# Self-loop term of both graph-convolution layers moved from a TensorE identity matmul to the Vector engine

A Trainium2 kernel in raw Bass, reviewed for correctness before it was run.

## The reference

~~~python
import numpy as np
import jax
import jax.numpy as jnp
def _softmax(x, axis=-1):
    return jax.nn.softmax(x, axis=axis)
def _gelu(x):
    return jax.nn.gelu(x, approximate=True)
def _silu(x):
    return jax.nn.silu(x)
def _sigmoid(x):
    return jax.nn.sigmoid(x)
def _layernorm(x, axis=-1, eps=1e-05):
    m = jnp.mean(x, axis=axis, keepdims=True)
    v = jnp.var(x, axis=axis, keepdims=True)
    return (x - m) / jnp.sqrt(v + eps)
def _scatter_add(tgt, idx, src, axis=0):
    return tgt.at[idx].add(src)
def _segment_sum(src, seg, n):
    return jax.ops.segment_sum(src, seg, n)
kernel_name = 'mk_gps_d1_gnn_r8_fda3bc'
def setup_inputs(seed: int=0):
    np.random.seed(seed)
    _w = jnp.asarray
    def _rec_inputs():
        import jax
        import jax.numpy as jnp
        _gk = jax.random.key(seed)
        x = -0.000124 + 1 * jax.random.normal(jax.random.fold_in(_gk, 1), (6250, 256), jnp.float32)
        src = jax.random.randint(jax.random.fold_in(_gk, 2), (200000,), 0, 6250, jnp.int32)
        dst = jax.random.randint(jax.random.fold_in(_gk, 3), (200000,), 0, 6250, jnp.int32)
        _o = jnp.argsort(dst, stable=True)
        src = src[_o]
        dst = dst[_o]
        edge_weight = jax.random.uniform(jax.random.fold_in(_gk, 12), (200000,), jnp.float32, 0.0, 0.999999)
        return (x, src, dst, edge_weight)
    x, src, dst, edge_weight = _rec_inputs()
    def _L0_gnn_setup():
        import jax, jax.numpy as jnp
        import numpy as np
        N_NODES = 18870
        N_EDGES = 150000
        DIM = 256
        EPS = 1e-05
        def _layer_norm(x, g, b):
            mu = jnp.mean(x, axis=-1, keepdims=True)
            var = jnp.mean(jnp.square(x - mu), axis=-1, keepdims=True)
            return (x - mu) * jax.lax.rsqrt(var + EPS) * g + b
        def _gcn_conv(x, edge_index, edge_weight, W, b):
            n = x.shape[0]
            row, col = (edge_index[0], edge_index[1])
            loop = jnp.arange(n, dtype=row.dtype)
            row = jnp.concatenate([row, loop])
            col = jnp.concatenate([col, loop])
            ew = jnp.concatenate([edge_weight, jnp.ones((n,), dtype=x.dtype)])
            deg = jax.ops.segment_sum(ew, col, num_segments=n)
            dis = jnp.where(deg > 0, jax.lax.rsqrt(jnp.where(deg > 0, deg, 1.0)), 0.0)
            norm = dis[row] * ew * dis[col]
            h = x @ W.T
            msg = h[row] * norm[:, None]
            out = jax.ops.segment_sum(msg, col, num_segments=n)
            return out + b
        def _block(x, edge_index, edge_weight, g, bln, W, b):
            h = _layer_norm(x, g, bln)
            h = _gcn_conv(h, edge_index, edge_weight, W, b)
            h = jax.nn.relu(h)
            return x + h
        key = jax.random.key(seed)
        ks = jax.random.split(key, 8)
        s = 0.05
        return {'x': jax.random.normal(ks[0], (N_NODES, DIM), dtype=jnp.float32), 'edge_index': jax.random.randint(ks[1], (2, N_EDGES), 0, N_NODES, dtype=jnp.int64) if jax.config.jax_enable_x64 else jax.random.randint(ks[1], (2, N_EDGES), 0, N_NODES).astype(jnp.int32), 'edge_weight': jax.random.uniform(ks[2], (N_EDGES,), dtype=jnp.float32), 'ln6_g': jnp.ones((DIM,), jnp.float32), 'ln6_b': jnp.zeros((DIM,), jnp.float32), 'W6': jax.random.normal(ks[3], (DIM, DIM), jnp.float32) * s, 'b6': jnp.zeros((DIM,), jnp.float32), 'ln7_g': jnp.ones((DIM,), jnp.float32), 'ln7_b': jnp.zeros((DIM,), jnp.float32), 'W7': jax.random.normal(ks[4], (DIM, DIM), jnp.float32) * s, 'b7': jnp.zeros((DIM,), jnp.float32), 'Wp': jax.random.normal(ks[5], (DIM, DIM), jnp.float32) * s, 'bp': jnp.zeros((DIM,), jnp.float32)}
    _L0_gnn_all = _L0_gnn_setup()
    _L0_gnn_in = {k: v for k, v in _L0_gnn_all.items() if k in ('ln6_g', 'ln6_b', 'W6', 'b6', 'ln7_g', 'ln7_b', 'W7', 'b7', 'Wp', 'bp')}
    del _L0_gnn_all
    def _L0_mix_setup():
        import jax, jax.numpy as jnp
        import numpy as np
        NHEAD = 8
        ATT_EPS = 1e-06
        LN_EPS = 1e-05
        def _layernorm(x, g, b):
            mu = jnp.mean(x, axis=-1, keepdims=True)
            var = jnp.mean(jnp.square(x - mu), axis=-1, keepdims=True)
            return (x - mu) * jax.lax.rsqrt(var + LN_EPS) * g + b
        key = jax.random.key(seed)
        ks = jax.random.split(key, 7)
        N, L, C = (4, 2048, 256)
        s = 1.0 / np.sqrt(C)
        return {'x': jax.random.normal(ks[0], (N, L, C), jnp.float32), 'Wq': jax.random.normal(ks[1], (C, C), jnp.float32) * s, 'Wk': jax.random.normal(ks[2], (C, C), jnp.float32) * s, 'Wv': jax.random.normal(ks[3], (C, C), jnp.float32) * s, 'Wm': jax.random.normal(ks[4], (C, C), jnp.float32) * s, 'W1': jax.random.normal(ks[5], (2 * C, 2 * C), jnp.float32) * (1.0 / np.sqrt(2 * C)), 'W2': jax.random.normal(ks[6], (2 * C, C), jnp.float32) * (1.0 / np.sqrt(2 * C)), 'g1': jnp.ones((C,), jnp.float32), 'b1': jnp.zeros((C,), jnp.float32), 'g2': jnp.ones((C,), jnp.float32), 'b2': jnp.zeros((C,), jnp.float32)}
    _L0_mix_all = _L0_mix_setup()
    _L0_mix_in = {k: v for k, v in _L0_mix_all.items() if k in ('Wq', 'Wk', 'Wv', 'Wm', 'W1', 'W2', 'g1', 'b1', 'g2', 'b2')}
    del _L0_mix_all
    def _L0_ffn_setup():
        import jax, jax.numpy as jnp
        import numpy as np
        B, S, D, E, H, K = (4, 512, 256, 8, 512, 2)
        key = jax.random.key(seed)
        ks = jax.random.split(key, 6)
        x = jax.random.normal(ks[0], (B, S, D), jnp.float32)
        Wg = jax.random.normal(ks[1], (D, E), jnp.float32) * 0.02
        bg = jnp.zeros((E,), jnp.float32)
        W1 = jax.random.normal(ks[2], (E, D, H), jnp.float32) * 0.02
        b1 = jnp.zeros((E, H), jnp.float32)
        W2 = jax.random.normal(ks[3], (E, H, D), jnp.float32) * 0.02
        b2 = jnp.zeros((E, D), jnp.float32)
        return {'x': x, 'Wg': Wg, 'bg': bg, 'W1': W1, 'b1': b1, 'W2': W2, 'b2': b2}
    _L0_ffn_all = _L0_ffn_setup()
    _L0_ffn_in = {k: v for k, v in _L0_ffn_all.items() if k in ('Wg', 'bg', 'W1', 'b1', 'W2', 'b2')}
    del _L0_ffn_all
    return {'x': x, 'src': src, 'dst': dst, 'edge_weight': edge_weight, 'L0_gnn_ln6_g': _L0_gnn_in['ln6_g'], 'L0_gnn_ln6_b': _L0_gnn_in['ln6_b'], 'L0_gnn_W6': _L0_gnn_in['W6'], 'L0_gnn_b6': _L0_gnn_in['b6'], 'L0_gnn_ln7_g': _L0_gnn_in['ln7_g'], 'L0_gnn_ln7_b': _L0_gnn_in['ln7_b'], 'L0_gnn_W7': _L0_gnn_in['W7'], 'L0_gnn_b7': _L0_gnn_in['b7'], 'L0_gnn_Wp': _L0_gnn_in['Wp'], 'L0_gnn_bp': _L0_gnn_in['bp'], 'L0_mix_Wq': _L0_mix_in['Wq'], 'L0_mix_Wk': _L0_mix_in['Wk'], 'L0_mix_Wv': _L0_mix_in['Wv'], 'L0_mix_Wm': _L0_mix_in['Wm'], 'L0_mix_W1': _L0_mix_in['W1'], 'L0_mix_W2': _L0_mix_in['W2'], 'L0_mix_g1': _L0_mix_in['g1'], 'L0_mix_b1': _L0_mix_in['b1'], 'L0_mix_g2': _L0_mix_in['g2'], 'L0_mix_b2': _L0_mix_in['b2'], 'L0_ffn_Wg': _L0_ffn_in['Wg'], 'L0_ffn_bg': _L0_ffn_in['bg'], 'L0_ffn_W1': _L0_ffn_in['W1'], 'L0_ffn_b1': _L0_ffn_in['b1'], 'L0_ffn_W2': _L0_ffn_in['W2'], 'L0_ffn_b2': _L0_ffn_in['b2']}
def reference(x, src, dst, edge_weight, L0_gnn_ln6_g, L0_gnn_ln6_b, L0_gnn_W6, L0_gnn_b6, L0_gnn_ln7_g, L0_gnn_ln7_b, L0_gnn_W7, L0_gnn_b7, L0_gnn_Wp, L0_gnn_bp, L0_mix_Wq, L0_mix_Wk, L0_mix_Wv, L0_mix_Wm, L0_mix_W1, L0_mix_W2, L0_mix_g1, L0_mix_b1, L0_mix_g2, L0_mix_b2, L0_ffn_Wg, L0_ffn_bg, L0_ffn_W1, L0_ffn_b1, L0_ffn_W2, L0_ffn_b2):
    import jax
    import jax.numpy as jnp
    def _L0_gnn_ref(x, edge_index, edge_weight, ln6_g, ln6_b, W6, b6, ln7_g, ln7_b, W7, b7, Wp, bp):
        import jax, jax.numpy as jnp
        import numpy as np
        N_NODES = 18870
        N_EDGES = 150000
        DIM = 256
        EPS = 1e-05
        def _layer_norm(x, g, b):
            mu = jnp.mean(x, axis=-1, keepdims=True)
            var = jnp.mean(jnp.square(x - mu), axis=-1, keepdims=True)
            return (x - mu) * jax.lax.rsqrt(var + EPS) * g + b
        def _gcn_conv(x, edge_index, edge_weight, W, b):
            n = x.shape[0]
            row, col = (edge_index[0], edge_index[1])
            loop = jnp.arange(n, dtype=row.dtype)
            row = jnp.concatenate([row, loop])
            col = jnp.concatenate([col, loop])
            ew = jnp.concatenate([edge_weight, jnp.ones((n,), dtype=x.dtype)])
            deg = jax.ops.segment_sum(ew, col, num_segments=n)
            dis = jnp.where(deg > 0, jax.lax.rsqrt(jnp.where(deg > 0, deg, 1.0)), 0.0)
            norm = dis[row] * ew * dis[col]
            h = x @ W.T
            msg = h[row] * norm[:, None]
            out = jax.ops.segment_sum(msg, col, num_segments=n)
            return out + b
        def _block(x, edge_index, edge_weight, g, bln, W, b):
            h = _layer_norm(x, g, bln)
            h = _gcn_conv(h, edge_index, edge_weight, W, b)
            h = jax.nn.relu(h)
            return x + h
        x = _block(x, edge_index, edge_weight, ln6_g, ln6_b, W6, b6)
        x = _block(x, edge_index, edge_weight, ln7_g, ln7_b, W7, b7)
        return x @ Wp.T + bp
    def _L0_mix_ref(x, Wq, Wk, Wv, Wm, W1, W2, g1, b1, g2, b2):
        import jax, jax.numpy as jnp
        import numpy as np
        NHEAD = 8
        ATT_EPS = 1e-06
        LN_EPS = 1e-05
        def _layernorm(x, g, b):
            mu = jnp.mean(x, axis=-1, keepdims=True)
            var = jnp.mean(jnp.square(x - mu), axis=-1, keepdims=True)
            return (x - mu) * jax.lax.rsqrt(var + LN_EPS) * g + b
        N, L, C = x.shape
        H = NHEAD
        D = C // H
        q = (x @ Wq).reshape(N, L, H, D)
        k = (x @ Wk).reshape(N, L, H, D)
        v = (x @ Wv).reshape(N, L, H, D)
        Q = jax.nn.elu(q) + 1.0
        K = jax.nn.elu(k) + 1.0
        v = v / L
        KV = jnp.einsum('nshd,nshv->nhdv', K, v)
        Z = 1.0 / (jnp.einsum('nlhd,nhd->nlh', Q, K.sum(axis=1)) + ATT_EPS)
        msg = jnp.einsum('nlhd,nhdv,nlh->nlhv', Q, KV, Z) * L
        msg = msg.reshape(N, L, C) @ Wm
        msg = _layernorm(msg, g1, b1)
        h = jnp.concatenate([x, msg], axis=-1) @ W1
        h = jax.nn.relu(h) @ W2
        msg = _layernorm(h, g2, b2)
        return x + msg
    def _L0_ffn_ref(x, Wg, bg, W1, b1, W2, b2):
        import jax, jax.numpy as jnp
        import numpy as np
        B, S, D, E, H, K = (4, 512, 256, 8, 512, 2)
        Bv, Sv, Dv = x.shape
        gate_scores = x @ Wg + bg
        _, idx = jax.lax.top_k(gate_scores, K)
        mask = jax.nn.one_hot(idx, E, dtype=x.dtype).sum(axis=-2)
        xf = x.reshape(-1, Dv)
        mf = mask.reshape(-1, E)
        h = jax.nn.gelu(jnp.einsum('td,edh->teh', xf, W1) + b1[None], approximate=False)
        y = jnp.einsum('teh,ehd->ted', h, W2) + b2[None]
        out = jnp.einsum('ted,te->td', y, mf)
        return out.reshape(Bv, Sv, Dv)
    edge_index = jnp.stack([src, dst])
    xn = _layernorm(x, axis=-1)
    x = x + _L0_gnn_ref(xn, edge_index, edge_weight, L0_gnn_ln6_g, L0_gnn_ln6_b, L0_gnn_W6, L0_gnn_b6, L0_gnn_ln7_g, L0_gnn_ln7_b, L0_gnn_W7, L0_gnn_b7, L0_gnn_Wp, L0_gnn_bp) + _L0_mix_ref(xn[None], L0_mix_Wq, L0_mix_Wk, L0_mix_Wv, L0_mix_Wm, L0_mix_W1, L0_mix_W2, L0_mix_g1, L0_mix_b1, L0_mix_g2, L0_mix_b2)[0]
    x = x + _L0_ffn_ref(_layernorm(x, axis=-1)[None], L0_ffn_Wg, L0_ffn_bg, L0_ffn_W1, L0_ffn_b1, L0_ffn_W2, L0_ffn_b2)[0]
    return x
_drawn_inputs = setup_inputs
def setup_inputs(seed=0):
    import zlib
    import numpy as np
    out = dict(_drawn_inputs(seed))
    spreads = {'L0_gnn_ln6_g': (1.0, 0.6),
     'L0_gnn_ln6_b': (0.0, 0.32),
     'L0_gnn_b6': (0.0, 0.314),
     'L0_gnn_ln7_g': (1.0, 0.6),
     'L0_gnn_ln7_b': (0.0, 0.38),
     'L0_gnn_b7': (0.0, 0.321),
     'L0_gnn_bp': (0.0, 0.1),
     'L0_mix_g1': (1.0, 0.2),
     'L0_mix_b1': (0.0, 0.1),
     'L0_mix_g2': (1.0, 0.2),
     'L0_mix_b2': (0.0, 0.1),
     'L0_ffn_bg': (0.0, 0.1),
     'L0_ffn_b1': (0.0, 0.548),
     'L0_ffn_b2': (0.0, 0.1)}
    factors = {}
    for name, (base, spread) in spreads.items():
        noise = np.random.default_rng([zlib.crc32(name.encode()), seed]).standard_normal(out[name].shape)
        drawn = base * np.exp(spread * noise) if base else spread * noise
        out[name] = jnp.asarray(drawn.astype(out[name].dtype))
    for name, factor in factors.items():
        out[name] = (out[name] * factor).astype(out[name].dtype)
    return out
~~~

## The kernel before

This version passed the check below.

Parts that the change does not touch are left out, as marked.

~~~python
from contextlib import ExitStack
import numpy as np
import concourse.bass as bass
from concourse import mybir
ALU = mybir.AluOpType
ACT = mybir.ActivationFunctionType
AX = mybir.AxisListType
F32 = mybir.dt.float32
I32 = mybir.dt.int32
BF16 = mybir.dt.bfloat16
F16 = mybir.dt.float16
P = 128
N_NODES, N_EDGES, D = 6250, 200000, 256
KB = D // P
W = -(-N_NODES // P)
NCH = -(-N_EDGES // P)
U = 4
PIECES = 8
STATIC = U * PIECES
SLOTS = 16
EARLY = 2, 1
RU = 2
NCOL = -(-(NCH + STATIC + 2 * U) // 8) * 8
RB = -(-NCH // P)
REST_FROM = NCOL
HEADS, HD = 8, 32
HPB = P // HD
NE, HID = 8, 512
HBLK = HID // P
EW_COLS = NE * (KB * HID + HBLK * D)
EW_STEP = -(-EW_COLS // W // 8) * 8
Z_UP, W_UP, H_UP = 1024.0, 1024.0, 256.0
HALVES = ((0, 0), (0, 1), (1, 0))
EPS = 1e-5
ATT_EPS = 1e-6
Q, QN = 4, P // 4
PARTS = 3
XG = 7
H_ACT = 4 * XG
RSQRT_BITS = 0x5F3759DF
NEWTON = 3
LN_LINKS = 5 + 3 * NEWTON
WEIGHT_LOADS = 20
N_CONSTS = 16
# ... lines 45 to 52 left out
def gps_kernel(nc, x, src_cols, dst_cols, ew_cols, dst_rows, vecs, W6T, W7T, WpT, Wq, Wk, Wv, Wm, W1, W2,
               ln_cols, mix_cols, Wg, bg, eW, eb1, eb2, out):
    with ExitStack() as ctx:
        def sb(name, shape, dt=F32):
            return ctx.enter_context(nc.sbuf_tensor(name, shape, dt))
        sems = {}
        class Sems:
            def __getitem__(self, name):
                if name not in sems:
                    sems[name] = ctx.enter_context(nc.semaphore(name))
# ... lines 63 to 65 left out
        xn_d = nc.dram_tensor("xn_d", [(W + 1) * P, D], F32).ap()
        h1_d = nc.dram_tensor("h1_d", [(W + 2) * P, D], F32).ap()
        h2_d = nc.dram_tensor("h2_d", [(W + 2) * P, D], F32).ap()
        x1_d = nc.dram_tensor("x1_d", [(W + 1) * P, D], F32).ap()
        r_d = nc.dram_tensor("r_d", [(W + 1) * P, D], F32).ap()
# ... lines 71 to 129 left out
        bank = [ctx.enter_context(nc.psum_tensor(f"bank{i}", [P, 512], F32)) for i in range(8)]
# ... lines 131 to 142 left out
        touch = [flat_ss[:, i * W * RB:(i + 1) * W * RB].rearrange("p (w b) -> p w b", w=W) for i in range(3)]
        assert 3 * W * RB <= SLOTS * P
        dst_i = dst_f[:, :].bitcast(I32)
        xh = experts[:, 0:W * D].rearrange("p (t d) -> p t d", t=W)
# ... lines 147 to 161 left out
        cmin, cmax = tail.take(RB), tail.take(RB)
        room = Carve(flat_gs, 0, SLOTS * D)
        wide_s = room.take(NCOL)
        dst_q = room.take(NCOL, BF16)
# ... lines 166 to 183 left out
        def _(sp):
# ... lines 185 to 194 left out
            for i in range(5):
                sp.dma_start(vec[:, i, :], vecs[i:i + 1, :].to_broadcast([P, D])).then_inc(s["weights_in"], 16)
                n += 1
            with nc.allow_non_contiguous_dma(reason="a few columns"):
# ... lines 199 to 209 left out
            def tile(t, b):
                r0 = sp.snap(t * P) if not isinstance(t, int) else t * P
                sp.wait_ge(s["xn_done"], t + 1)
                sp.dma_start(xn_d[bass.ds(r0, P), :], t_b[b][:, :]).then_inc(s[f"xn_out{b}"], 16)
            tile(0, 0)
            with sp.Fori(0, (W - 1) // 2) as p:
# ... lines 216 to 218 left out
            for q in range(Q):
                sp.dma_start(dis[q * QN:(q + 1) * QN, 1:W + 1], dis_q[:, q, :]).then_inc(s["dis_in"], 16)
            for n in range(W // XG):
                mine = n % 2 == 0
                g = n // 2 if mine else H_ACT // XG + n // 2
                sp.wait_ge(s["h_dve" if mine else "h_act"], (n // 2 + 1) * XG)
                sp.dma_start(h1_d[(g * XG + 1) * P:((g + 1) * XG + 1) * P, :].rearrange("(t p) d -> p t d", p=P),
                             xh[:, g * XG:(g + 1) * XG, :]).then_inc(s["h1_out"], 16)
            sp.wait_ge(s["blank_out"], 16 * 6)
            sp.wait_ge(s["kv_acc"], W)
            sp.wait_ge(s["h1_out"], 16 * (W // XG))
            for b in range(2):
                sp.wait_ge(s[f"xn_out{b}"], 16 * ((W + 1 - b) // 2))
            sp.sem_inc(s["table1"], 1)
            sp.dma_start(hself[:, :], rows(h1_d, 1)).then_inc(s["self_in"], 16)
            sp.dma_start(u1[:, :], rows(xn_d, 0)).then_inc(s["xn_in"], 16)
            with sp.Fori(0, W) as w:
                here, after, after2 = sp.snap(w * P), sp.snap((w + 1) * P), sp.snap((w + 2) * P)
                piece = sp.snap(w * EW_STEP)
                sp.wait_ge(s["ew_low"], w)
                sp.dma_start(ew_in[:, :], eW[:, bass.ds(piece, EW_STEP)]).then_inc(s["experts_in"], 16)
                sp.wait_ge(s["self_used"], w + 1)
                sp.dma_start(hself[:, :], h1_d[bass.ds(after2, P), :]).then_inc(s["self_in"], 16)
                sp.wait_ge(s["r_done"], w)
                sp.dma_start(u2[:, :], x[bass.ds(here, P), :]).then_inc(s["x_again"], 16)
                sp.wait_ge(s["xn1_tp"], w + 1)
                sp.wait_ge(s["xn_kept"], w + 1)
                sp.dma_start(u1[:, :], xn_d[bass.ds(after, P), :]).then_inc(s["xn_in"], 16)
                sp.wait_ge(s["h2_done"], w + 1)
                sp.dma_start(h2_d[bass.ds(here, P), :], u4[:, :]).then_inc(s["h2_out"], 16)
                sp.wait_ge(s["x1_done"], w + 1)
                sp.dma_start(x1_d[bass.ds(here, P), :], u5[:, :]).then_inc(s["x1_out"], 16)
                sp.wait_ge(s["r_done"], w + 1)
                sp.dma_start(r_d[bass.ds(after, P), :], u6[:, :]).then_inc(s["r_out"], 16)
            sp.wait_ge(s["h2_done"], W + 1)
            sp.dma_start(rows(h2_d, W), u4[:, :]).then_inc(s["h2_out"], 16)
            sp.wait_ge(s["h2_out"], 16 * (W + 1))
            sp.wait_ge(s["x1_out"], 16 * W)
            sp.wait_ge(s["r_out"], 16 * W)
            sp.wait_ge(s["self_in"], 16 * (W + 1))
            sp.wait_ge(s["xn_in"], 16 * (W + 1))
            sp.sem_inc(s["table2"], 1)
            sp.dma_start(hself[:, :], rows(h2_d, 1)).then_inc(s["self2_in"], 16)
            sp.dma_start(u1[:, :], rows(x1_d, 0)).then_inc(s["x1_in"], 16)
            def out_tile(w):
                sp.wait_ge(s["facc"], (NE + 1) * (w + 1))
                sp.dma_start(rows(out, w), u8[:, :]).then_inc(s["out_stored"], 16)
            def r_tile(w):
                sp.wait_ge(s["x3_done"], w)
                sp.dma_start(u2[:, :], rows(r_d, w)).then_inc(s["r_in"], 16)
            with sp.Fori(0, W) as w:
                here, nxt, nxt2 = sp.snap(w * P), sp.snap((w + 1) * P), sp.snap((w + 2) * P)
                sp.wait_ge(s["x3_done"], w)
                sp.dma_start(u2[:, :], r_d[bass.ds(here, P), :]).then_inc(s["r_in"], 16)
                sp.wait_ge(s["self2_used"], w + 1)
                sp.dma_start(hself[:, :], h2_d[bass.ds(nxt2, P), :]).then_inc(s["self2_in"], 16)
                sp.wait_ge(s["x2_done"], w + 2)
                sp.dma_start(u1[:, :], x1_d[bass.ds(nxt, P), :]).then_inc(s["x1_in"], 16)
                sp.wait_ge(s["facc"], (NE + 1) * (w + 1))
                sp.dma_start(out[bass.ds(here, P), :], u8[:, :]).then_inc(s["out_stored"], 16)
            r_tile(W)
            out_tile(W)
            out_tile(W + 1)
            sp.wait_ge(s["out_stored"], 16 * (W + 2))
            sp.wait_ge(s["self2_in"], 16 * (W + 1))
            sp.wait_ge(s["x1_in"], 16 * (W + 1))
        @block.gpsimd
        def _(pool):
            c = s["consts"]
            n = 0
            def const(ins):
                nonlocal n
                n += 1
                ins.then_inc(c, 1)
            const(pool.memset(ident[:, :], 0.0))
            const(pool.memset(ones_row[:, :], 1.0))
            const(pool.memset(zero_tile[:, :], 0.0))
            const(pool.memset(headmask[:, :], 1.0))
            const(pool.memset(valid[:, :], 1.0))
            const(pool.memset(lowtri[:, :, :], 1.0))
            const(pool.iota(iota_p[:, :], [[1, P]], channel_multiplier=0, allow_small_or_imprecise_dtypes=True))
            const(pool.iota(iota_q[:, :], [[1, Q * W]], channel_multiplier=0, allow_small_or_imprecise_dtypes=True))
            const(pool.memset(win_first[:, W:W + 1], 0.0))
            const(pool.iota(win_first[:, 0:W], [[P, W]], channel_multiplier=0, allow_small_or_imprecise_dtypes=True))
            const(pool.iota(chunk_id[:, :], [[P, RB]], channel_multiplier=1, allow_small_or_imprecise_dtypes=True))
            pool.wait_ge(c, n)
            const(pool.affine_select(out=ident[:, :], in_=ident[:, :], compare_op=ALU.not_equal, fill=1.0, base=0,
                                     pattern=[[-1, P]], channel_multiplier=1))
            const(pool.affine_select(out=valid[:, :], in_=valid[:, :], compare_op=ALU.is_ge, fill=0.0,
# ... lines 308 to 318 left out
            def gathers(layer, table):
                pool.wait_ge(s[f"table{layer + 1}"], 1)
                def groups(w, some):
                    for n in range(some.start * U, some.stop * U):
                        slot = n % SLOTS
                        if n % U == 0:
                            pool.wait_ge(s["idx_set"], layer * W * STATIC + w * STATIC + n + U)
                            pool.sem_inc(s["pool_gate"], 1)
                        pool.indirect_dma_start(
                            gs[:, slot, :], None, table[:, :],
                            bass.IndirectOffsetOnAxis(ap=idx_s[:, slot:slot + 1], axis=0)).then_inc(s[f"main_in{slot}"], 16)
                def rest(n_rest, base):
# ... lines 331 to 350 left out
        def _(act):
            act.wait_ge(s["consts"], N_CONSTS)
            def xn_tile(t, b, p):
                act.wait_ge(s[f"xn_out{b}"], 16 * p)
                act.wait_ge(s["xn_tp"], t)
                act.activation(t_b[b][:, :], xh[:, bass.ds(t, 1), :], ACT.Identity, scale=rstd_all[:, bass.ds(t, 1)],
                               bias=shift_all[:, bass.ds(t, 1)]).then_inc(s["xn_done"], 1)
            def turned(t):
# ... lines 359 to 383 left out
            with act.Fori(H_ACT, W) as t:
                act.activation(xh[:, bass.ds(t, 1), :], xh[:, bass.ds(t, 1), :], ACT.Copy,
                               scale=dis[:, bass.ds(t + 1, 1)]).then_inc(s["h_act"], 1)
            def next_h(w):
                act.wait_ge(s["z1_tp"], w + 1)
                act.wait_ge(s["h7_ps"], w)
                act.copy(zT[:, :, :], half(1)).then_inc(s["z1T_set"], 1)
            def next_h_scaled(w):
                act.wait_ge(s["h7_ps"], w + 1)
                act.wait_ge(s["h2_out"], 16 * w)
                act.activation(u4[:, :], wide(7), ACT.Copy, scale=dis[:, bass.ds(w, 1)]).then_inc(s["h2_done"], 1)
            with act.Fori(0, W) as w:
                act.wait_ge(s["xn1_tp"], w + 1)
# ... lines 397 to 420 left out
            act.wait_ge(s["y1_ps"], W)
            def window2(w, epilogue=True):
                act.wait_ge(s["zn_set"], w)
                act.wait_ge(s["hid_ps"], NE * w)
# ... lines 425 to 473 left out
        def _(dve):
# ... lines 475 to 572 left out
            dve.wait_ge(s["tab_set"], 7)
            def degrees(t, b, lo, next_first=False):
                mine = iota_qb[:, bass.ds(t * Q, Q)]
                if not isinstance(t, int):
# ... lines 577 to 636 left out
            n = Q * W
            deg, pos, y, t1, t2 = (v[0:QN, 0:n] for v in (u5, u6, u7, t_c[0], t_c[1]))
            ch.link(dve.tensor_scalar(deg, deg_q[:, :], 1.0, None, ALU.add))
            ch.link(dve.tensor_scalar(pos, deg, 0.0, None, ALU.is_gt))
            ch.link(dve.tensor_scalar(deg, deg, float(np.finfo(np.float32).tiny), None, ALU.max))
            inv_sqrt(dve, ch, deg, t1, y, t2)
            dve.memset(dis[:, 0:1], 0.0)
            dve.tensor_tensor(dis_q[:, :, :].rearrange("p q w -> p w q"), y.rearrange("p (w q) -> p w q", q=Q),
                              pos.rearrange("p (w q) -> p w q", q=Q), ALU.mult).then_inc(s["dis_set"], 1)
            dve.wait_ge(s["dis_in"], 16 * Q)
            dve.wait_ge(s["h_set"], W)
            with dve.Fori(0, H_ACT) as t:
                row = xh[:, bass.ds(t, 1), :].rearrange("p a b -> p (a b)")
                dve.tensor_scalar(row, row, dis[:, bass.ds(t + 1, 1)], None, ALU.mult).then_inc(s["h_dve"], 1)
            dve.wait_ge(s["kv_acc"], W)
            for k in range(KB):
# ... lines 653 to 658 left out
            def scatter_group(v, k, first):
                dve.wait_ge(s["main_used"], v + k * U + U)
                slot = k * U % SLOTS
                dve.tensor_copy(idx_s[:, slot:slot + U], src_row[:, bass.ds(first + k * U, U)]).then_inc(s["idx_set"], U)
                for j in range(U):
                    c = first + (k * U + j)
                    m = dve.tensor_scalar(ss[:, slot + j, :], iw[:, :], dst_f[:, bass.ds(c, 1)],
                                          ew[:, bass.ds(c, 1)], ALU.is_equal, ALU.mult)
                m.then_inc(s["main_set"], U)
# ... lines 668 to 688 left out
            def window1(w, last=False):
# ... lines 690 to 692 left out
                for k in range(PIECES):
# ... lines 694 to 704 left out
                    if k == 1:
# ... lines 706 to 708 left out
                        dve.wait_ge(s["nd_ps"], w)
                        dve.scalar_tensor_tensor(out=t_b[0][:, :], in0=wide(2), scalar=0.0, in1=t_a[1][:, :],
                                                 op0=ALU.max, op1=ALU.add).then_inc(s["q_done"], 1)
                    if k == 2:
                        dve.wait_ge(s["nd_ps"], w + 1)
                        nd = half(3, P + HPB)
                        tc.link(dve.tensor_scalar(zden[:, :, :], nd[:, :, P:P + HPB], ATT_EPS, None, ALU.add))
                        tc.link(dve.reciprocal(zrec[:, :, :], zden[:, :, :]))
                        dve.wait_ge(s["msg_tp"], w)
                        for kb in range(KB):
                            m = dve.tensor_tensor(
                                u8[:, kb * P:(kb + 1) * P].rearrange("p (h d) -> p h d", h=HPB),
                                nd[:, kb, 0:P].rearrange("p (h d) -> p h d", h=HPB),
                                zrec[:, kb, :].unsqueeze(2).to_broadcast([P, HPB, HD]), ALU.mult)
                        m.then_inc(s["msg_done"], 1)
                    if k == 4:
                        dve.wait_ge(s["m_ps"], w + 1)
                        layer_norm(dve, tc, (wide(4), u7[:, :]))[0].then_inc(s["mn_done"], 1)
                    if k == 6:
                        dve.wait_ge(s["x_again"], 16 * (w + 1))
                        dve.wait_ge(s["xn_kept"], w + 1)
                        tc.link(dve.tensor_tensor(t_c[0][:, :], xn_keep[:, :], u2[:, :], ALU.add))
                        tc.link(dve.tensor_tensor(t_c[0][:, :], t_c[0][:, :], vec[:, 5, :], ALU.add))
                    if k == 5:
                        piece = bass.ds(w * EW_STEP, EW_STEP)
                        dve.wait_ge(s["ew_high"], w + 1)
                        dve.scalar_tensor_tensor(out=ew_part[1][:, piece], in0=ew_in[:, :], scalar=W_UP,
                                                 in1=ew_part[0][:, piece], op0=ALU.mult,
                                                 op1=ALU.subtract).then_inc(s["ew_low"], 1)
                    if k + 5 < PIECES:
                        scatter_group(v, k + 5, lo)
                scatter_group(v_next, 2, first)
                dve.wait_ge(s["rest_used"], end + off + RU)
                dve.scalar_tensor_tensor(out=t_b[1][:, :], in0=acc, scalar=dis[:, bass.ds(w + 1, 1)], in1=vec[:, 0, :],
                                         op0=ALU.mult, op1=ALU.add).then_inc(s["acc_read"], 1)
                scatter_group(v_next, 3, first)
                dve.wait_ge(s["acc_read"], w + 1)
                dve.wait_ge(s["x1_out"], 16 * w)
                dve.scalar_tensor_tensor(out=u5[:, :], in0=t_b[1][:, :], scalar=0.0, in1=xn_keep[:, :], op0=ALU.max,
                                         op1=ALU.add).then_inc(s["x1_done"], 1)
                dve.wait_ge(s["x1_done"], w + 1)
                dve.wait_ge(s["z1_tp"], w + 1)
                dve.wait_ge(s["y1_ps"], w + 1)
                z_ins, y_ins = layer_norm(dve, tc, (u5[:, :], u3[:, :]), (wide(4), t_c[1][:, :]))
                z_ins.then_inc(s["z1_done"], 1)
                tc.link(y_ins)
                if not last:
                    scatter_group(v_next, 4, first)
                tc.link(dve.tensor_tensor(t_c[1][:, :], t_c[1][:, :], vec[:, 3, :], ALU.mult))
                dve.wait_ge(s["r_out"], 16 * w)
                dve.tensor_tensor(u6[:, :], t_c[1][:, :], t_c[0][:, :], ALU.add).then_inc(s["r_done"], 1)
                assert tc.n == tc.per, tc.n
            with dve.Fori(0, W - 1) as w:
                window1(w)
            window1(W - 1, last=True)
            dve.wait_ge(s["x1_out"], 16 * W)
            dve.wait_ge(s["r_out"], 16 * W)
# ... lines 766 to 783 left out
            def window2(w, msgs=True, epilogue=True):
                dve.wait_ge(s["zc_high"], w + 1)
                dve.scalar_tensor_tensor(out=nT_part[1][:, :, :], in0=zT[:, :, :], scalar=Z_UP, in1=nT_part[0][:, :, :],
                                         op0=ALU.mult, op1=ALU.subtract).then_inc(s["zc_set"], 1)
                if msgs:
                    lo = first_column(dve, w)
                    v = (W + w) * STATIC
# ... lines 791 to 794 left out
                dve.wait_ge(s["mask_set"], w + 1)
                tc = Chain(dve, s["dve_l2"], LN_LINKS + 5, w)
                for k in range(PIECES):
                    if k:
                        hidden_low(w, k - 1)
                    if msgs and k == 6:
                        set_rest(1, w)
                        scatter_rest(lo, end, off)
                    if k > 1:
                        add_expert(w, k - 2)
                    if msgs and k + 4 < PIECES:
                        scatter_group(v, k + 4, lo)
                    if msgs and k == 3:
                        end, off = end_column(dve, 1, w)
                        first, v_next = first_column(dve, w + 1), (W + w + 1) * STATIC
                    if msgs and k == 5:
                        dve.wait_ge(s["main_set"], v + STATIC)
                        set_window(1, w + 1, w + 1)
                        scatter_group(v_next, 0, first)
                    if msgs and k == 6:
                        scatter_group(v_next, 1, first)
                    if msgs and k == 7:
                        scatter_group(v_next, 2, first)
                    if epilogue and k == 1:
                        dve.wait_ge(s["p_ps"], w + 1)
                        dve.wait_ge(s["r_in"], 16 * (w + 1))
                        dve.tensor_tensor(u4[:, :], wide(4), u2[:, :], ALU.add).then_inc(s["x3_done"], 1)
                        dve.wait_ge(s["x3_done"], w + 1)
                        dve.wait_ge(s["z3_tp"], w)
                        layer_norm(dve, tc, (u4[:, :], u5[:, :]))[0].then_inc(s["z3_done"], 1)
                    if epilogue and k == 4:
                        dve.wait_ge(s["g_ps"], w + 1)
                        tc.link(dve.tensor_tensor(lg[:, :], bank[3][:, 0:NE], bgr[:, :], ALU.add))
# ... lines 828 to 830 left out
                        tc.link(dve.tensor_tensor(cmp2[:, :, :], other, mine, ALU.is_equal))
                        tc.link(dve.tensor_tensor(cmp2[:, :, :], cmp2[:, :, :], lowtri[:, :, :], ALU.mult))
                        tc.link(dve.tensor_tensor(cmp1[:, :, :], cmp1[:, :, :], cmp2[:, :, :], ALU.add))
                        tc.link(dve.tensor_reduce(rank[:, :], cmp1[:, :, :], AX.X, ALU.add))
                        dve.tensor_scalar(mask_n[:, :], rank[:, :], 2.0, None, ALU.is_lt).then_inc(s["mask_done"], 1)
                    if epilogue and k == 6:
                        dve.wait_ge(s["b2_ps"], w + 1)
                        dve.wait_ge(s["facc"], (NE + 1) * w + 1)
                        dve.tensor_tensor(u6[:, :], wide(4), u4[:, :], ALU.add).then_inc(s["x3b_done"], 1)
                if epilogue:
                    assert tc.n == tc.per, tc.n
                hidden_low(w, NE - 1)
                add_expert(w, NE - 2)
                if msgs:
                    dve.wait_ge(s["rest_used"], end + off + RU)
                    dve.scalar_tensor_tensor(out=u7[:, :], in0=acc, scalar=dis[:, bass.ds(w + 1, 1)], in1=vec[:, 1, :],
                                             op0=ALU.mult, op1=ALU.add).then_inc(s["acc2_read"], 1)
                    scatter_group(v_next, 3, first)
                    dve.wait_ge(s["acc2_read"], w + 1)
                    dve.wait_ge(s["x1_in"], 16 * (w + 1))
                    dve.wait_ge(s["x2_tp"], w + 1)
                    dve.scalar_tensor_tensor(out=u3[:, :], in0=u7[:, :], scalar=0.0, in1=u1[:, :], op0=ALU.max,
                                             op1=ALU.add).then_inc(s["x2_done"], 1)
                add_expert(w, NE - 1)
            with dve.Fori(0, W) as w:
                window2(w)
            window2(W, msgs=False)
            window2(W + 1, msgs=False, epilogue=False)
        @block.tensor
        def _(pe):
            pe.sem_inc(s["main_used"], SLOTS)
            pe.sem_inc(s["rest_used"], REST_FROM + RU)
            pe.sem_inc(s["rest_set"], REST_FROM)
# ... lines 864 to 866 left out
            pe.wait_ge(s["weights_in"], 16 * WEIGHT_LOADS)
            def mm(out_ap, lhsT, rhs, first, last, **kw):
                return pe.matmul(out_ap, lhsT, rhs, start=first, stop=last, **kw)
            for i, wt in enumerate((w6, w7)):
                for k in range(KB):
                    m = mm(bank[1 + i][0:1, 0:D], lncol[:, 2 * i + 1, k:k + 1], wt[:, k, :], k == 0, k == KB - 1)
                m.then_inc(s["shift_ps"], 1)
            for j in range(HBLK):
                for k in range(KB):
                    m = mm(bank[3][:, j:j + 1], w1[:, KB + k, j * P:(j + 1) * P], mixcol[:, 1, k:k + 1], k == 0,
                           k == KB - 1)
            m.then_inc(s["shift_ps"], 1)
            for k in range(KB):
                mm(bank[5 + k][:, 0:P + 1], zero_tile[:, 0:P], zero_tile[:, 0:P + 1], True, True)
            pe.wait_ge(s["weights_set"], 1)
            mm(wide(2), ones_row[:, :], hb[:, 0, :], True, True).then_inc(s["hb_ps"], 1)
            def flip(b, src, done):
                for k in range(KB):
                    m = pe.transpose(half(b)[:, k, :], src[:, k * P:(k + 1) * P], ident[:, :])
                m.then_inc(done, 1)
            def by_rows(b, xt, wt, done, bias=None):
                if bias is not None:
                    mm(wide(b), ones_row[:, :], bias, True, False)
                for k in range(KB):
                    m = mm(wide(b), xt[:, k, :], wt[:, k, :], bias is None and k == 0, k == KB - 1)
                m.then_inc(done, 1)
            def turn(t, b):
                pe.wait_ge(s["xn_done"], t + 1)
                pe.wait_ge(s["xT_set"], t)
                flip(1, t_b[b], s["xn_tp"])
            def degrees(t, b):
                pe.wait_ge(s["deg_set"], t + 1)
                pe.wait_ge(s["deg_read"], t)
                for c in range(STATIC):
                    mm(bank[0][0:QN, 0:PARTS * Q], oh_node[b][:, c, :], oh_w[b][:, c, :, :].rearrange("p a q -> p (a q)"),
                       c == 0, True, skip_group_check=True)
            def degrees_rest(n, base):
                with pe.Fori(0, n, RU) as i:
                    pe.wait_ge(s["deg_rest_set"], base + i + RU)
                    for c in range(RU):
                        m = mm(bank[0][0:QN, 0:PARTS * Q], ohr_node[:, c, :],
                               ohr_w[:, c, :, :].rearrange("p a q -> p (a q)"), False, True, skip_group_check=True)
                    m.then_inc(s["deg_rest_used"], RU)
                mm(bank[2][0:1, 0:1], zero_tile[:, 0:1], zero_tile[:, 0:1], True, True).then_inc(s["deg_ps"], 1)
            def tile(t, following=True):
                pe.wait_ge(s["xT_set"], t + 1)
                pe.wait_ge(s["k_done"], t)
# ... lines 914 to 920 left out
            def kv(t):
                pe.wait_ge(s["k_done"], t + 1)
                pe.wait_ge(s["v_set"], t + 1)
                for k in range(KB):
                    m = mm(bank[5 + k][:, 0:P + 1], u1[:, k * P:(k + 1) * P], vx[:, k, :], False, True,
                           skip_group_check=True)
                m.then_inc(s["kv_acc"], 1)
            pe.wait_ge(s["tab_set"], 7)
            turn(0, 0)
            degrees(0, 0)
            degrees_rest(*rest_table(pe, 0, 0))
            with pe.Fori(0, (W - 1) // 2) as p:
                for b in (1, 0):
                    t = 2 * p + (1 - b)
                    ranges = tile(t)
                    turn(t + 1, b)
                    degrees(t + 1, b)
                    degrees_rest(*ranges)
                    kv(t)
            tile(W - 1, following=False)
            kv(W - 1)
            def messages(turn, v, k):
                pe.wait_ge(s["main_set"], v + k * U + U)
                for n in range(k * U, k * U + U):
                    pe.wait_ge(s[f"main_in{n % SLOTS}"], 16 * (turn * (STATIC // SLOTS) + n // SLOTS + 1))
                    mm(acc, ss[:, n % SLOTS, :], gs[:, n % SLOTS, :], False, True,
                       skip_group_check=True).then_inc(s["main_used"], 1)
            def rest_messages(n, base):
                with pe.Fori(0, n, RU) as i:
                    pe.wait_ge(s["rest_set"], base + i + (REST_FROM + RU))
                    for j in range(RU):
                        pe.wait_ge(s[f"rest_in{j}"], (base + i) * (16 // RU) + 16)
                        mm(acc, sr[:, j, :], gr[:, j, :], False, True, skip_group_check=True).then_inc(s["rest_used"], 1)
            pe.wait_ge(s["kvx_set"], 1)
            pe.wait_ge(s["tab_set"], 7)
            def next_h_turn(w):
                pe.wait_ge(s["z1_done"], w + 1)
                pe.wait_ge(s["z1T_set"], w)
                flip(1, u3, s["z1_tp"])
            def next_h(w):
                pe.wait_ge(s["z1T_set"], w + 1)
                pe.wait_ge(s["h2_done"], w)
                by_rows(7, zT, w7, s["h7_ps"], bias=hb[:, 1, :])
            with pe.Fori(0, W) as w:
                v = w * STATIC
                pe.wait_ge(s["acc_read"], w)
                pe.wait_ge(s["self_in"], 16 * (w + 1))
                mm(acc, ident[:, :], hself[:, :], True, True).then_inc(s["self_used"], 1)
                for k in range(PIECES):
                    messages(w, v, k)
                    if k == 0:
                        pe.wait_ge(s["xn_in"], 16 * (w + 1))
                        pe.wait_ge(s["mnT_set"], w)
                        flip(5, u1, s["xn1_tp"])
                    if k == 1:
                        pe.wait_ge(s["xn1T_set"], w + 1)
                        pe.wait_ge(s["q_done"], w)
                        for j in range(KB):
                            for i in range(KB):
                                m = mm(half(2)[:, j, :], wq[:, i, j * P:(j + 1) * P], xT[:, i, :], i == 0, i == KB - 1)
                        m.then_inc(s["q_ps"], 1)
                    if k == 2:
                        pe.wait_ge(s["q_done"], w + 1)
                        pe.wait_ge(s["msg_done"], w)
                        for j in range(KB):
                            m = mm(half(3, P + HPB)[:, j, :], t_b[0][:, j * P:(j + 1) * P], kvx[:, j, :], True, True)
                        m.then_inc(s["nd_ps"], 1)
                        next_h_turn(w)
# ... lines 989 to 996 left out
                    if k == 5:
                        pe.wait_ge(s["mn_done"], w + 1)
                        flip(5, u7, s["mn_tp"])
                    if k == 6:
                        pe.wait_ge(s["mnT_set"], w + 1)
                        pe.wait_ge(s["hr_done"], HBLK * w)
                        for j in range(HBLK):
                            for i in range(2 * KB):
                                m = mm(bank[6][:, j * P:(j + 1) * P], w1[:, i, j * P:(j + 1) * P],
                                       (xT if i < KB else nT)[:, i % KB, :], i == 0, i == 2 * KB - 1)
                        m.then_inc(s["hh_ps"], 1)
                        n_rest, base = rest_table(pe, 0, w)
                    if k == 7:
                        pe.wait_ge(s["hr_done"], HBLK * (w + 1))
                        for i in range(HBLK):
                            m = mm(wide(4), hT[0][:, i, :], w2[:, i, :], i == 0, i == HBLK - 1)
                        m.then_inc(s["y1_ps"], 1)
                rest_messages(n_rest, base)
# ... lines 1015 to 1019 left out
            def hidden(w, e):
                pe.wait_ge(s["zc_set"], w + 1)
                pe.wait_ge(s["gelu_done"], HBLK * (NE * w + max(e - 1, 0)))
                for j in range(HBLK):
                    for i in range(KB):
                        for a, b in HALVES:
                            m = mm(bank[(6, 2)[e % 2]][:, j * P:(j + 1) * P], ew1[a][:, e, i, j * P:(j + 1) * P],
                                   nT_part[b][:, i, :], i == 0 and (a, b) == HALVES[0],
                                   i == KB - 1 and (a, b) == HALVES[-1])
                m.then_inc(s["hid_ps"], 1)
            def expert_out(w, e):
                pe.wait_ge(s["h_low"], NE * w + e + 1)
                pe.wait_ge(s["facc"], (NE + 1) * w + (e if e >= 2 else 0))
                for i in range(HBLK):
                    for b, a in HALVES:
                        m = mm(wide((7, 5)[e % 2]), hT_part[e % 2][b][:, i, :], ew2[a][:, e, i, :],
                               i == 0 and (b, a) == HALVES[0], i == HBLK - 1 and (b, a) == HALVES[-1])
                m.then_inc(s["y_ps"], 1)
            def window2(w, msgs=True, epilogue=True):
                if msgs:
                    v = (W + w) * STATIC
                    pe.wait_ge(s["acc2_read"], w)
                    pe.wait_ge(s["self2_in"], 16 * (w + 1))
                    mm(acc, ident[:, :], hself[:, :], True, True).then_inc(s["self2_used"], 1)
                for k in range(PIECES):
                    if msgs:
                        messages(W + w, v, k)
                    if epilogue and k == 0:
                        pe.wait_ge(s["x2_done"], w + 1)
                        pe.wait_ge(s["zn_set"], w)
                        flip(1, u3, s["x2_tp"])
                    if epilogue and k == 1:
                        pe.wait_ge(s["x2T_set"], w + 1)
                        pe.wait_ge(s["x3b_done"], w)
                        by_rows(4, xT, wp, s["p_ps"])
                    if epilogue and k == 3:
                        pe.wait_ge(s["z3_done"], w + 1)
                        flip(1, u5, s["z3_tp"])
                    if epilogue and k == 4:
                        pe.wait_ge(s["zn_set"], w + 1)
                        pe.wait_ge(s["maskT_set"], w)
                        for i in range(KB):
                            m = mm(bank[3][:, 0:NE], zT[:, i, :], wg[:, i, :], i == 0, i == KB - 1)
                        m.then_inc(s["g_ps"], 1)
                    if epilogue and k == 5:
                        pe.wait_ge(s["mask_done"], w + 1)
                        pe.transpose(bank[3][0:NE, P // 2:P // 2 + P], mask_n[:, :], ident[:, :]).then_inc(s["mt_ps"], 1)
                    if epilogue and k == 6:
                        pe.wait_ge(s["maskT_set"], w + 1)
                        pe.wait_ge(s["x3_done"], w + 1)
                        mm(wide(4), maskT[:, :], eb2r[:, :], True, True).then_inc(s["b2_ps"], 1)
                    hidden(w, k)
                    if msgs and k == 7:
                        rest_messages(n_rest, base)
                    if k:
                        expert_out(w, k - 1)
                    if msgs and k == 6:
                        n_rest, base = rest_table(pe, 1, w)
                expert_out(w, NE - 1)
            with pe.Fori(0, W) as w:
                window2(w)
            window2(W, msgs=False)
            window2(W + 1, msgs=False, epilogue=False)
def kernel(**inputs):
    import concourse.bacc as bacc
# ... lines 1085 to 1110 left out
    }
    nc = bacc.Bacc("TRN2", target_bir_lowering=False, num_devices=1)
    args = [nc.dram_tensor(f"in_{n}", v.shape, mybir.dt.from_np(v.dtype), kind="ExternalInput").ap()
            for n, v in arrays.items()]
    out = nc.dram_tensor("out", ((W + 2) * P, D), F32, kind="ExternalOutput").ap()
# ... lines 1116 to 1119 left out
~~~

## The change

Each window of 128 nodes used to open its PSUM accumulator with an identity matmul of the self rows `hself`. The change drops that matmul in both layers and lets the first edge message open the accumulator with `start`. The Vector engine now folds the self term and the bias in place, `hself = hself * dis + bias`, in the middle of the window, and the closing instruction computes `acc * dis + hself`. The reload of `hself` for the next window is therefore held until the closing instruction has read it.

~~~diff
--- before.py
+++ after.py
@@ -236,9 +236,9 @@
                 here, after, after2 = sp.snap(w * P), sp.snap((w + 1) * P), sp.snap((w + 2) * P)
                 piece = sp.snap(w * EW_STEP)
                 sp.wait_ge(s["ew_low"], w)
                 sp.dma_start(ew_in[:, :], eW[:, bass.ds(piece, EW_STEP)]).then_inc(s["experts_in"], 16)
-                sp.wait_ge(s["self_used"], w + 1)
+                sp.wait_ge(s["acc_read"], w + 1)
                 sp.dma_start(hself[:, :], h1_d[bass.ds(after2, P), :]).then_inc(s["self_in"], 16)
                 sp.wait_ge(s["r_done"], w)
                 sp.dma_start(u2[:, :], x[bass.ds(here, P), :]).then_inc(s["x_again"], 16)
                 sp.wait_ge(s["xn1_tp"], w + 1)
@@ -269,9 +269,9 @@
             with sp.Fori(0, W) as w:
                 here, nxt, nxt2 = sp.snap(w * P), sp.snap((w + 1) * P), sp.snap((w + 2) * P)
                 sp.wait_ge(s["x3_done"], w)
                 sp.dma_start(u2[:, :], r_d[bass.ds(here, P), :]).then_inc(s["r_in"], 16)
-                sp.wait_ge(s["self2_used"], w + 1)
+                sp.wait_ge(s["acc2_read"], w + 1)
                 sp.dma_start(hself[:, :], h2_d[bass.ds(nxt2, P), :]).then_inc(s["self2_in"], 16)
                 sp.wait_ge(s["x2_done"], w + 2)
                 sp.dma_start(u1[:, :], x1_d[bass.ds(nxt, P), :]).then_inc(s["x1_in"], 16)
                 sp.wait_ge(s["facc"], (NE + 1) * (w + 1))
@@ -720,8 +720,12 @@
                                 u8[:, kb * P:(kb + 1) * P].rearrange("p (h d) -> p h d", h=HPB),
                                 nd[:, kb, 0:P].rearrange("p (h d) -> p h d", h=HPB),
                                 zrec[:, kb, :].unsqueeze(2).to_broadcast([P, HPB, HD]), ALU.mult)
                         m.then_inc(s["msg_done"], 1)
+                    if k == 3:
+                        dve.wait_ge(s["self_in"], 16 * (w + 1))
+                        dve.scalar_tensor_tensor(out=hself[:, :], in0=hself[:, :], scalar=dis[:, bass.ds(w + 1, 1)],
+                                                 in1=vec[:, 0, :], op0=ALU.mult, op1=ALU.add).then_inc(s["self_done"], 1)
                     if k == 4:
                         dve.wait_ge(s["m_ps"], w + 1)
                         layer_norm(dve, tc, (wide(4), u7[:, :]))[0].then_inc(s["mn_done"], 1)
                     if k == 6:
@@ -738,9 +742,10 @@
                     if k + 5 < PIECES:
                         scatter_group(v, k + 5, lo)
                 scatter_group(v_next, 2, first)
                 dve.wait_ge(s["rest_used"], end + off + RU)
-                dve.scalar_tensor_tensor(out=t_b[1][:, :], in0=acc, scalar=dis[:, bass.ds(w + 1, 1)], in1=vec[:, 0, :],
+                dve.wait_ge(s["self_done"], w + 1)
+                dve.scalar_tensor_tensor(out=t_b[1][:, :], in0=acc, scalar=dis[:, bass.ds(w + 1, 1)], in1=hself[:, :],
                                          op0=ALU.mult, op1=ALU.add).then_inc(s["acc_read"], 1)
                 scatter_group(v_next, 3, first)
                 dve.wait_ge(s["acc_read"], w + 1)
                 dve.wait_ge(s["x1_out"], 16 * w)
@@ -806,8 +811,12 @@
                         scatter_group(v, k + 4, lo)
                     if msgs and k == 3:
                         end, off = end_column(dve, 1, w)
                         first, v_next = first_column(dve, w + 1), (W + w + 1) * STATIC
+                    if msgs and k == 3:
+                        dve.wait_ge(s["self2_in"], 16 * (w + 1))
+                        dve.scalar_tensor_tensor(out=hself[:, :], in0=hself[:, :], scalar=dis[:, bass.ds(w + 1, 1)],
+                                                 in1=vec[:, 1, :], op0=ALU.mult, op1=ALU.add).then_inc(s["self2_done"], 1)
                     if msgs and k == 5:
                         dve.wait_ge(s["main_set"], v + STATIC)
                         set_window(1, w + 1, w + 1)
                         scatter_group(v_next, 0, first)
@@ -842,9 +851,10 @@
                 hidden_low(w, NE - 1)
                 add_expert(w, NE - 2)
                 if msgs:
                     dve.wait_ge(s["rest_used"], end + off + RU)
-                    dve.scalar_tensor_tensor(out=u7[:, :], in0=acc, scalar=dis[:, bass.ds(w + 1, 1)], in1=vec[:, 1, :],
+                    dve.wait_ge(s["self2_done"], w + 1)
+                    dve.scalar_tensor_tensor(out=u7[:, :], in0=acc, scalar=dis[:, bass.ds(w + 1, 1)], in1=hself[:, :],
                                              op0=ALU.mult, op1=ALU.add).then_inc(s["acc2_read"], 1)
                     scatter_group(v_next, 3, first)
                     dve.wait_ge(s["acc2_read"], w + 1)
                     dve.wait_ge(s["x1_in"], 16 * (w + 1))
@@ -942,9 +952,9 @@
             def messages(turn, v, k):
                 pe.wait_ge(s["main_set"], v + k * U + U)
                 for n in range(k * U, k * U + U):
                     pe.wait_ge(s[f"main_in{n % SLOTS}"], 16 * (turn * (STATIC // SLOTS) + n // SLOTS + 1))
-                    mm(acc, ss[:, n % SLOTS, :], gs[:, n % SLOTS, :], False, True,
+                    mm(acc, ss[:, n % SLOTS, :], gs[:, n % SLOTS, :], n == 0, True,
                        skip_group_check=True).then_inc(s["main_used"], 1)
             def rest_messages(n, base):
                 with pe.Fori(0, n, RU) as i:
                     pe.wait_ge(s["rest_set"], base + i + (REST_FROM + RU))
@@ -963,10 +973,8 @@
                 by_rows(7, zT, w7, s["h7_ps"], bias=hb[:, 1, :])
             with pe.Fori(0, W) as w:
                 v = w * STATIC
                 pe.wait_ge(s["acc_read"], w)
-                pe.wait_ge(s["self_in"], 16 * (w + 1))
-                mm(acc, ident[:, :], hself[:, :], True, True).then_inc(s["self_used"], 1)
                 for k in range(PIECES):
                     messages(w, v, k)
                     if k == 0:
                         pe.wait_ge(s["xn_in"], 16 * (w + 1))
@@ -1038,10 +1046,8 @@
             def window2(w, msgs=True, epilogue=True):
                 if msgs:
                     v = (W + w) * STATIC
                     pe.wait_ge(s["acc2_read"], w)
-                    pe.wait_ge(s["self2_in"], 16 * (w + 1))
-                    mm(acc, ident[:, :], hself[:, :], True, True).then_inc(s["self2_used"], 1)
                 for k in range(PIECES):
                     if msgs:
                         messages(W + w, v, k)
                     if epilogue and k == 0:
~~~

## The check

The check is the build for the chip, then a run in the instruction-level simulator with its race detector on. The run must end, and the outputs must be finite and agree with the reference within bounds. The ways it can end:

A. it passes
B. a data race: two accesses to the same memory (SBUF, PSUM or DRAM) that nothing orders, a PSUM bank conflict among them
C. a semaphore race: a wait that different increments can meet, or an increment or clear that is not ordered with a wait and can change what the wait sees
D. deadlock or hang: instructions wait on each other for ever, whether the build finds the cycle, the simulator stops, or the run times out
E. NaN or inf turns up in an output or on the way
F. wrong values: finite, but they differ from the reference by more than the check allows
G. a read of memory that was never written or still holds another tile's data, or an access out of bounds
H. the build refuses the kernel: no space, an operand or instruction that the hardware rules do not allow, or a check of the builder such as low-precision accumulation
I. the chip stops the program with an error

## The review, before the run

**Order on the sync queue, layer 1 (least trusted).** The reload of `hself` moved from `self_used` to `sp.wait_ge(s["acc_read"], w + 1)`. The old signal came from the first PE instruction of window w. The new one comes from a DVE instruction after the whole `for k in range(PIECES)` loop.

The sync queue runs in order, so what stands behind this wait matters. In the same trip come `sp.dma_start(u2[:, :], x[bass.ds(here, P), :]).then_inc(s["x_again"], 16)`, the reload of `u1`, and the stores of h2, x1 and r.

DVE in window w, at `k == 6`, runs `dve.wait_ge(s["x_again"], 16 * (w + 1))`. With w = 0:
- DVE needs `x_again` >= 16. The only visible increment is in sync trip 0, behind the new wait.
- Sync needs `acc_read` >= 1. The only increment is on DVE's `t_b[1]` instruction, after k = 7 of window 0.
- DVE is in order, so it stops at k = 6 and never gets there.

That is a closed cycle of two engines in the first trip.

Could either count be primed in the lines left out? `x_again` loads `x` at `here` = w·P and window w consumes it, so 16·(w+1) counts exactly these loads. A spare 16 would have let DVE read `u2` before its load in the old, passing version. `acc_read` cannot be ahead either: `pe.wait_ge(s["acc_read"], w)` and DVE's own `acc_read >= w + 1` both rely on exact counts. No third party breaks the cycle.

**Does DVE get as far as k = 6?** At k = 5 it needs `ew_high`, which follows from `ew_in`, and that load is issued before the new wait. At k = 3 the new wait for `self_in` >= 16 is met by the load before the loop. At k = 4 `m_ps` depends on work that the first `u1` load feeds. Any earlier stop would be a hang too.

**Layer 2.** The same substitution uses `acc2_read`. The `u2` load for `r_in` stands before the new wait. The following `x1_in` load already waits for `x2_done >= w + 2`. DVE's `x1_in >= 16 * (w + 1)` is covered by the load before the loop plus the earlier trips. No cycle here.

**`hself` accesses.** DMA write, then DVE rewrite (`self_in`), then DVE read (`self_done >= w + 1`), then the next DMA (`acc_read >= w + 1`). This is fully ordered, and `self2_in`, `self2_done` and `acc2_read` do the same in layer 2. PE no longer reads `hself`.

**Accumulator.** `n == 0` is true once per window, at the first message of piece 0. Its output is the whole `acc`, so every element is overwritten before anything adds to it. The Trainium skill's PSUM page says such a start clears the bits of the whole bank on the written quadrants; the removed matmul had the same footprint. It still follows `acc_read >= w`, so the previous window has been read.

**Ordering lost with PE's `self_in` wait.** Messages still wait on `main_in`. Those gathers follow `table1`, which sync raises after the same completions that preceded the `hself` load.

**Counts.** `self_done` and `self2_done` rise by one per window and are waited for at w + 1. `self_in` still ends at 16·(W+1). The two `*_used` semaphores have no waiter left.

**Numerics and shapes.** dis·(sum + self) + b becomes dis·sum + (dis·self + b), the same up to rounding. `dis[:, w + 1]` is the column the closing instruction uses. Both new operations are [128, 256] fp32 and in place with unit step.

Chances: A 2%, B 1%, C 1%, D 94%, E 0.5%, F 0.5%, G 0.5%, H 0.5%, I 0%.

Forecast: D

## The result

The version deadlocked.

~~~text
DeadlockException: Deadlock detected!
simulate(): machine quiescent with 5 timeline(s) still parked — deadlock:
  core 0 I-1085: parked on SemWait { wait: SyncWait { sync_type: semaphore, id: 123, ant_name: Some("xn1_tp"), wait_mode: sem_ge_reg, wait_value: None, wait_reg: Some("Activation_tmp_1082") }, receive_overhead_ns: 4 }
  core 0 I-2759: parked on SemWait { wait: SyncWait { sync_type: semaphore, id: 122, ant_name: Some("x_again"), wait_mode: sem_ge_reg, wait_value: None, wait_reg: Some("DVE_tmp_2550") }, receive_overhead_ns: 11 }
  core 0 I-320: parked on SemWait { wait: SyncWait { sync_type: semaphore, id: 142, ant_name: Some("idx_set"), wait_mode: sem_ge_reg, wait_value: None, wait_reg: Some("Pool_tmp_317") }, receive_overhead_ns: 8 }
  core 0 I-6028: parked on SemWait { wait: SyncWait { sync_type: semaphore, id: 120, ant_name: Some("acc_read"), wait_mode: sem_ge_reg, wait_value: None, wait_reg: Some("SP_tmp_161") }, receive_overhead_ns: 0 }
  core 0 I-6319: parked on SemWait { wait: SyncWait { sync_type: semaphore, id: 120, ant_name: Some("acc_read"), wait_mode: sem_ge_reg, wait_value: None, wait_reg: Some("PE_PE___fori_4566_i_snap_4569") }, receive_overhead_ns: 12 }
  Core 0: DVE waits for SP, SP waits for DVE.
  The program has branches, so an instruction said to be still to come may never run.
  Core 0: DVE is stuck at I-2759 (EventSemaphore, just before kernel.py:734): x_again (Sem122) is 0 and must be >= 16. SP I-180 (DMACopy, kernel.py:243) would add 16, but comes 3 instructions after I-6028, where SP is stuck.
  Core 0: SP is stuck at I-6028 (FusedRegOps, just before kernel.py:241): acc_read (Sem120) is 0 and must be >= 1. DVE I-2816 (TensorScalarPtr, kernel.py:747) would add 1, but comes 18 instructions after I-2759, where DVE is stuck; 1 more instruction would add to it.
  Core 0: ACT is stuck at I-1085 (EventSemaphore, just before kernel.py:398): xn1_tp (Sem123) is 1 and must be >= 2. PE I-4598 (Matmult, kernel.py:895) adds 1 on each pass of its loop, and PE is stuck in that loop at I-6319.
  Core 0: PE is stuck at I-6319 (FusedRegOps, just before kernel.py:879): acc_read (Sem120) is 0 and must be >= 1. DVE I-2816 (TensorScalarPtr, kernel.py:747) would add 1, but comes 18 instructions after I-2759, where DVE is stuck; 1 more instruction would add to it.
  Core 0: PL is stuck at I-320 (EventSemaphore, just before kernel.py:327): idx_set (Sem142) is 40 and must be >= 44. DVE I-2363 (TensorCopy, kernel.py:662) adds 4 on each pass of its loop, and DVE is stuck in that loop at I-2759; 22 more instructions would add to it.
~~~

## The repair

A later version passed the same check. Against the failing version:

~~~diff
--- before.py
+++ after.py
@@ -231,27 +231,27 @@
                 sp.wait_ge(s[f"xn_out{b}"], 16 * ((W + 1 - b) // 2))
             sp.sem_inc(s["table1"], 1)
             sp.dma_start(hself[:, :], rows(h1_d, 1)).then_inc(s["self_in"], 16)
             sp.dma_start(u1[:, :], rows(xn_d, 0)).then_inc(s["xn_in"], 16)
             with sp.Fori(0, W) as w:
                 here, after, after2 = sp.snap(w * P), sp.snap((w + 1) * P), sp.snap((w + 2) * P)
                 piece = sp.snap(w * EW_STEP)
                 sp.wait_ge(s["ew_low"], w)
                 sp.dma_start(ew_in[:, :], eW[:, bass.ds(piece, EW_STEP)]).then_inc(s["experts_in"], 16)
-                sp.wait_ge(s["acc_read"], w + 1)
-                sp.dma_start(hself[:, :], h1_d[bass.ds(after2, P), :]).then_inc(s["self_in"], 16)
                 sp.wait_ge(s["r_done"], w)
                 sp.dma_start(u2[:, :], x[bass.ds(here, P), :]).then_inc(s["x_again"], 16)
                 sp.wait_ge(s["xn1_tp"], w + 1)
                 sp.wait_ge(s["xn_kept"], w + 1)
                 sp.dma_start(u1[:, :], xn_d[bass.ds(after, P), :]).then_inc(s["xn_in"], 16)
                 sp.wait_ge(s["h2_done"], w + 1)
                 sp.dma_start(h2_d[bass.ds(here, P), :], u4[:, :]).then_inc(s["h2_out"], 16)
+                sp.wait_ge(s["acc_read"], w + 1)
+                sp.dma_start(hself[:, :], h1_d[bass.ds(after2, P), :]).then_inc(s["self_in"], 16)
                 sp.wait_ge(s["x1_done"], w + 1)
                 sp.dma_start(x1_d[bass.ds(here, P), :], u5[:, :]).then_inc(s["x1_out"], 16)
                 sp.wait_ge(s["r_done"], w + 1)
                 sp.dma_start(r_d[bass.ds(after, P), :], u6[:, :]).then_inc(s["r_out"], 16)
             sp.wait_ge(s["h2_done"], W + 1)
             sp.dma_start(rows(h2_d, W), u4[:, :]).then_inc(s["h2_out"], 16)
             sp.wait_ge(s["h2_out"], 16 * (W + 1))
             sp.wait_ge(s["x1_out"], 16 * W)
             sp.wait_ge(s["r_out"], 16 * W)
~~~

## Which parts matter

Each of these was run through the same check:

- only the part of the repair at lines 240 to 241 (from `sp.wait_ge(s["acc_read"], w + 1)`) of the failing version: deadlocked, as before
- only the part of the repair at lines 249 to 249 (from `sp.wait_ge(s["x1_done"], w + 1)`) of the failing version: deadlocked, as before

## Why

**The fault.** In layer 1 the change put a wait for the end of a window in front of a load that the same window needs.

In code order, a trip of the sync loop in the failing version reads:
- load `ew_in`
- `sp.wait_ge(s["acc_read"], w + 1)`
- reload `hself`
- `sp.wait_ge(s["r_done"], w)`
- load `u2`, with `.then_inc(s["x_again"], 16)`

In code order, DVE's `window1` reads:
- at `k == 6`, `dve.wait_ge(s["x_again"], 16 * (w + 1))`
- after the `PIECES` loop, the instruction that writes `t_b[1]`, with `.then_inc(s["acc_read"], 1)`

So on each queue the wait comes before the increment that the other queue needs. With w = 0, sync needs `acc_read` >= 1 before it can issue the load that adds 16 to `x_again`. DVE needs `x_again` >= 16 before it can reach the instruction that adds 1 to `acc_read`. The tool reports both counts at 0, and "Core 0: DVE waits for SP, SP waits for DVE." It places the load 3 instructions after SP's stuck wait, and the `acc_read` increment 18 instructions after DVE's.

Before the change the wait was `self_used`, raised by the identity matmul that opened the window on PE. That increment did not lie behind DVE's `k == 6` of the same window, so sync moved on to the `u2` load.

**The other three engines are held up by the cycle.**
- PE wants `acc_read` >= 1. In `pe.wait_ge(s["acc_read"], w)` that value means w = 1, so PE has finished window 0.
- ACT wants `xn1_tp` >= 2, which is w = 1 in `act.wait_ge(s["xn1_tp"], w + 1)`. PE would add that in window 1.
- Pool wants `idx_set` >= 44 and sees 40. Window 0 accounts for 32 and two groups of window 1 for 8. The next four come from `scatter_group(v_next, 2, first)`, behind DVE's stuck wait.

**The repair.** It moves the wait and the `hself` reload together to just before `sp.wait_ge(s["x1_done"], w + 1)`. The `u2` load is now issued without waiting for the end of window w. On DVE, `x1_done` rises after `acc_read` in the same window, so sync already had to wait past that point there. The `acc_read` wait therefore no longer holds back anything that DVE needs in order to reach it.

This is a cure. The guard is kept: the reload still cannot overwrite `hself` before the closing instruction has read it. The load still belongs to trip w and serves window w + 1, where DVE waits for `self_in` at 16·(w + 2).

**The parts.** The runs show that neither half is enough. With only the insertion, the early wait stays in front of the `u2` load, so the same cycle stands. With only the removal, nothing in the loop reloads `hself`. By the code `self_in` then stays at 16, and DVE's new wait at `k == 3` of window 1 asks for 32. The messages of those two runs are not printed, so the places where they stop are inferred from the code.

The repair leaves alone layer 2's `acc2_read` wait, the in-place update of `hself`, and the accumulator opened by `n == 0`. The repaired version passes with them, so they are not at fault.

## On a chip

It would hang on a chip as well, because both waits are real semaphore waits on in-order queues and every printed instruction that adds a missing count lies behind one of them. The Trainium skill's page on debugging hangs lists an unsatisfiable set of semaphore waits among the usual causes of a kernel hang. No chip run is shown.

## The review in hindsight

The review was right, on the cycle, the trip and the letter. The step that decided it was to ask what stands behind the moved wait on an in-order queue: "The sync queue runs in order, so what stands behind this wait matters." It then put numbers in for w = 0 on both sides and closed the escape that lines left out might have primed either count. The tool later showed both counts at 0.

It also separated the two layers correctly. In layer 2 the `u2` load stands before the new wait, and the next `u1` load already waited for a later event. The repair left that layer untouched and passed. Its finding that the accumulator start and the `hself` order are safe agrees with the repaired version, which keeps both.

## What to carry to other kernels

When a wait in the in-order instruction stream of an engine that issues DMAs is moved to a later event, list every DMA behind it and ask whether the engine that raises the event needs one of those DMAs first, directly or through another engine. The guarded buffer can be perfectly ordered while an unrelated load queued behind the wait closes a cycle. A place next to another wait that is already as late is a candidate, to be checked in the same way; move the wait and its DMA together, and check that the DMA is still issued in time for its consumer. The same substitution can be safe in one loop and fatal in another, so check the order of each loop separately.
